# A change to a kernel

A Trainium2 kernel in raw Bass. Each change is traced through the code before it is run; then its result is given, and at the end why.

## The inputs

From the reference program:

~~~python
kernel_name = 'mk_cond_seq_d2_seqx_r4_d7c5d6'
~~~

The reference program's inputs, by name, type and shape:

~~~text
x: float32 [64, 64, 512]
itok_B_17_1546: int32 [64]
itok_B_1_2: int32 [64]
_lenS: int32 [64]
L0_cond_Wq: float32 [512, 512]
L0_cond_Wk: float32 [512, 512]
L0_cond_Wv: float32 [512, 512]
L0_cond_Wp: float32 [512, 512]
L0_cond_bp: float32 [512]
L0_cond_cW1: float32 [512, 2048]
L0_cond_cb1: float32 [2048]
L0_cond_cW2: float32 [2048, 512]
L0_cond_cb2: float32 [512]
L0_cond_mW1: float32 [1024, 2048]
L0_cond_mb1: float32 [2048]
L0_cond_mW2: float32 [2048, 512]
L0_cond_mb2: float32 [512]
L1_cond_W_down: float32 [3, 512, 256]
L1_cond_b_down: float32 [3, 256]
L1_cond_W_up: float32 [3, 256, 512]
L1_cond_b_up: float32 [3, 512]
L1_cond_gamma: float32 [3, 512]
L1_cond_beta: float32 [3, 512]
~~~

## The kernel

This version passes the check below. Parts that the changes do not touch are left out, as marked.

~~~python
from contextlib import ExitStack
import concourse.bass as bass
from concourse import mybir
P = 128
F32 = mybir.dt.float32
F32R = mybir.dt.float32r
I32 = mybir.dt.int32
ALU = mybir.AluOpType
ACT = mybir.ActivationFunctionType
AX_X = mybir.AxisListType.X
B, S, D = 64, 64, 512
H = 4 * D
R, KD = 3, 256
TOK = 512
NT = B * S // TOK
BT = TOK // S
DC = D // P
JH = H // P
NP = TOK // P
SCALE = float(D) ** -0.5
LN_EPS = 1e-5
NS = NT // 2
NQ = JH // 2
OB = (0, 2, 1, 3)
P1, P5, P7, P6, P2, P4, P3 = range(7)
FORM = (0, 2, 4, 5, 1, 3, 6)
BANK = (0, 3, 2, 1, 0, 2, 3)
RHS = ({P1: (0, 1), P2: (2, 3), P3: (6, 7), P5: (8, 9), P7: (10, 11), P6: (12, 13), P4: (4, 5)},
       {P1: (0, 2), P2: (1, 3), P3: (4, 8), P5: (5, 9), P7: (6, 10), P6: (7, 11), P4: (12, 13)})
B12 = (4, 5)
NF = 14
DIFF_A = tuple((k, h) for k in (P5, P7, P6, P4) for h in range(2))
RING = 6
C11, C21, C22, C12 = range(4)
NP_A = 4
QW = 2 * DC + NP_A + 7 * (2 * NQ - 1)
def ring_a(s, i):
    return QW * s + i
def ring_p(s, n):
    return QW * s + 2 * DC + n
def ring_q(Q, k):
    s, r = divmod(Q, 2 * NQ)
    return QW * s + 2 * DC + NP_A + 7 * (r - 1) + k
def nth(Q):
    s, r = divmod(Q, 2 * NQ)
    return (2 * NQ - 1) * s + r
def forms_before(g):
    return (len(DIFF_A) + NF) * (g // 2) + len(DIFF_A) * (g % 2)
PRE_W = (1, 1, 1, 1, 1, 1, 1, 0)
def pre_block(Q, place):
    s, r = divmod(Q, 2 * NQ)
    q = r - NQ
    if s + 1 < NS or q < 0 or place < 3 - PRE_W[q]:
        return None
    return sum(PRE_W[:q]) + place - (3 - PRE_W[q])
LATE = B - 2 * BT
# ... lines 57 to 63 stand in the diff
def program(nc, xT, xk, w1c, w1m, w2c, w2m, wqT, wkT, wvT, wp, bias, target, role,
            wd, wu, bd, bu, gamma, beta, out):
    wa_dram = nc.dram_tensor("wa_blocks", (2 * DC, P, D), F32).ap()
    z_dram = nc.dram_tensor("z_by_batch", (B, P, DC * S), F32).ap()
    cf_dram = nc.dram_tensor("cms", (NT, P, DC, TOK), F32).ap()
    wu_dram = nc.dram_tensor("wu_halves", (2, P, R * (KD // P) * D), F32).ap()
    bd_dram = nc.dram_tensor("bd_halves", (2, R * KD), F32).ap()
    ctx = ExitStack()
    with ctx:
        def sb(name, shape, dt=F32, on=ctx):
            return on.enter_context(nc.sbuf_tensor(name, shape, dt))
        def sem(name):
            return ctx.enter_context(nc.semaphore(name))
        def f32(ap):
            return ap.bitcast(F32)
        def hl(name, shape, on=ctx):
            return sb(name + "_hi", shape, F32R, on), sb(name + "_lo", shape, F32R, on)
        bias_sb = sb("bias_sb", [P, NBIAS])
        ident = sb("ident", [P, P])
        iota_p = sb("iota_p", [P, DC])
        iota_f = sb("iota_f", [P, NSLOT])
        ohb = sb("ohb", [P, DC, B])
        first_t = sb("first_t", [1, NPAIR], I32)
        second_t = sb("second_t", [1, NPAIR], I32)
        role_t = sb("role_t", [1, NPAIR], I32)
        bucol = sb("bucol", [P, R, DC])
        mhalf = sb("mhalf", [P, 1])
        ones2f = sb("ones2f", [P, P])
        ones2 = sb("ones2", [P, P], F32R)
        warm = sb("gelu_table", [P, 1])
        mx = sb("mx", [P, 1])
        nmx = sb("nmx", [P, 1])
        rs = sb("rs", [P, 1])
        rinv = sb("rinv", [P, 1])
        pe_ = sb("p_exp", [P, P])
        pn = sb("p_norm", [P, P])
        tgt_i = sb("tgt_i", [P, B], I32)
        tgt_f = sb("tgt_f", [P, B])
        with ExitStack() as l1_rows:
            gam = sb("gam", [P, R, D], on=l1_rows)
            bet = sb("bet", [P, R, D], on=l1_rows)
            yo = sb("yo", [P, UNROLL, D], on=l1_rows)
            yg = sb("yg", [P, 2, D], on=l1_rows)
        w1_hi, w1_lo = hl("w1", [P, RING, D])
        wr = sb("w1_blocks", [P, 7, D])
        wd_st = wr[:, 0:6, :].rearrange("p (r h) n -> p r (h n)", h=2)
        w2_st = sb("w2_st", [P, 2, D])
        with ExitStack() as at_pre:
            pt_hl = sb("pt_hi_lo", [P, 2, P], F32R, at_pre)
            s_sb = sb("s_sb", [P, S], on=at_pre)
        pre_x = sb("pre_x", [P, TOK])
        pre_hi = sb("pre_hi", [P, TOK], F32R)
        with ExitStack() as sorting:
            role_i = sb("role_i", [B, 1], I32, sorting)
            role_f = sb("role_f", [B, 1], on=sorting)
            batch_f = sb("batch_f", [B, 3], on=sorting)
            group_f = sb("group_f", [B, 1], on=sorting)
            onehot = sb("onehot", [B, NG], on=sorting)
            before = sb("before", [B, B], on=sorting)
# ... lines 123 to 125 left out
            half = sb("half", [B, NG], on=sorting)
            count = sb("count", [B, NG], on=sorting)
# ... lines 128 to 130 left out
            start = sb("start", [B, NG], on=sorting)
            rank_r = sb("rank_r", [B, NG], on=sorting)
            rank = sb("rank", [B, 1], on=sorting)
            slot1 = sb("slot1", [B, NSLOT], on=sorting)
            slots = sb("slots", [1, 3, NPAIR, 2], on=sorting)
            empty = sb("empty", [1, NPAIR, 2], on=sorting)
            fill = sb("fill", [1, 3, NPAIR], on=sorting)
            pick = sb("pick", [1, 3, NPAIR], on=sorting)
        with ExitStack() as l1_small:
            hs = sb("hs", [P, 2, KD], on=l1_small)
            ht_hi, ht_lo = hl("ht", [P, 2, KD], l1_small)
# ... lines 142 to 161 left out
        with ExitStack() as at_af:
            zr = sb("z_rest", [P, DC, TOK], on=at_af)
            zc = sb("z_cms", [P, DC, TOK], on=at_af)
            with ExitStack() as at_l1:
                wd_hi, wd_lo = hl("wd", [P, R, DC, KD], at_l1)
# ... lines 167 to 172 left out
        with ExitStack() as at_l1:
            wu_hi, wu_lo = hl("wu", [P, R, KD // P, D], at_l1)
            z_hi, z_lo = hl("z", [P, 2, DC, P], at_l1)
            brow = sb("brow", [P, R, KD], F32R, at_l1)
# ... lines 177 to 197 left out
        X = [bank(f"x{c}") for c in range(DC)]
        Y = [bank(f"y{c}") for c in range(DC)]
# ... lines 200 to 212 left out
        d_ps, ht_ps, u_ps = Y[0:2], Y[2:4], X
# ... lines 214 to 253 left out
        d_mm, hgelu_s, ht_mm, ht_hi_s, ht_lo_s = sem("down_mm"), sem("down_gelu"), sem("ht_mm"), sem("ht_hi_ready"), sem("ht_lo_ready")
        u_mm, st_s, mv_s, ve_s = sem("up_mm"), sem("stats"), sem("mean_var"), sem("var_eps")
        rstd_s, yg_s, yo_s = sem("rstd"), sem("times_gamma"), sem("row_ready")
        last_a = sem("last_first_stored")
        a_stored = [sem(f"first_stored{k}") for k in range(UNROLL)]
        b_stored = [sem(f"second_stored{k}") for k in range(UNROLL)]
# ... lines 260 to 278 left out
        def _(sp):
# ... lines 280 to 307 left out
                        for part in range(2):
                            sp.dma_start(wr[:, rows, part * (D // 2):(part + 1) * (D // 2)],
                                         w1m[2 * (q + NQ * side) + part].rearrange("p (i n) -> p i n", i=2)
                                         ).then_inc(raw_in, 16)
            def load_w2(Q):
                src = w2m if Q % (2 * NQ) >= NQ else w2c
                for j in range(2):
                    if Q:
                        sp.wait_ge(w2_lo_s, 2 * (Q - 1) + j + 1)
                    sp.dma_start(w2_st[:, j, :], src[Q % NQ + NQ * j]).then_inc(w2_loaded[j], 16)
            for s in range(NS):
                Q0 = 2 * NQ * s
                if s:
                    for i in (6, 7):
                        sp.wait_ge(w1_lo_s, ring_a(s, i - 6) + 1)
                        load_wa(s, i)
                else:
                    sp.wait_ge(wa_stored[0], 16)
                sp.wait_ge(w1_lo_s, ring_a(s, 7) + 1)
                load_blocks(Q0)
                load_w2(Q0)
                sp.wait_ge(w1_lo_s, ring_p(s, NP_A - 1) + 1)
                load_blocks(Q0 + 1)
                for r in range(2 * NQ):
                    Q = Q0 + r
                    if r:
                        load_w2(Q)
                    if r < 2 * NQ - 1:
                        sp.wait_ge(w1_lo_s, ring_q(Q + 1, 5) + 1)
                    if r < 2 * NQ - 2:
                        load_blocks(Q + 2)
                    elif r == 2 * NQ - 2 and s + 1 < NS:
                        sp.wait_ge(wa_stored[1], 16)
                        for i in range(6):
                            load_wa(s + 1, i)
                    elif r == 2 * NQ - 2:
                        sp.dma_start(wd_st, wd.rearrange("p r k n -> p r (k n)")).then_inc(wd_loaded, 16)
                    if r == NQ - 1:
                        for i, c in enumerate(OB):
                            sp.wait_ge(c1_s, DC * s + i + 1)
                            sp.dma_start(cf_dram[2 * s, :, c, :], f1[:, c, :]).then_inc(c1_stored[c], 16)
                        for i, c in enumerate(OB):
                            sp.wait_ge(part_s, 4 * Q + i + 1)
                            sp.dma_start(cf_dram[2 * s + 1, :, c, :], f2[:, c, :]).then_inc(c2_stored[c], 16)
            def store_z(t, tile, stored):
                sp.dma_start(z_dram[t * BT:(t + 1) * BT].rearrange("b p f -> p b f"),
                            tile[:].rearrange("p c n -> p (c n)").rearrange("p (b f) -> p b f", b=BT)
                            ).then_inc(stored, 16)
            def batch_of(table, n):
                return sp.value_load(table[0:1, n:n + 1], min_val=0, max_val=B - 1)
            def load_z(n, slot):
                batches_ = [batch_of(table, n) for table in (first_t, second_t)]
                if n >= 4:
                    sp.wait_ge(zl_s, n - 3)
                    sp.wait_ge(zf_s, n - 3)
                for k, b in enumerate(batches_):
                    sp.dma_start(zs[:, slot, k, :, :].rearrange("p c s -> p (c s)"),
                                 z_dram[bass.ds(b, 1)].rearrange("o p f -> (o p) f")).then_inc(zl[slot], 16)
            def store_second(n, u):
# ... lines 367 to 373 stand in the diff
            sp.wait_ge(sorted_s, 3)
            sp.wait_ge(z1_stored, (NS - 1) * 16)
            sp.wait_ge(z2_stored, (NS - 1) * 16)
            sp.wait_ge(prod[P3], (2 * NQ - 1) * NS)
            sp.wait_ge(pre_stored, 32 * (2 * R + 1))
            load_z(0, 0)
            sp.wait_ge(brow_zero, 1)
            sp.dma_start(f32(brow[0:2]).rearrange("p r n -> p (r n)"), bd_dram).then_inc(row_in, 16)
            load_z(1, 1)
            for n in range(2, 4):
                load_z(n, n)
            for h, half in enumerate((wu_hi, wu_lo)):
                sp.dma_start(f32(half[:]).rearrange("p r k n -> p (r k n)"), wu_dram[h]).then_inc(wu_in, 16)
            sp.dma_start(gam[:], gamma.to_broadcast([P, R, D])).then_inc(gb_loaded, 16)
            sp.dma_start(bet[:], beta.to_broadcast([P, R, D])).then_inc(gb_loaded, 16)
            for n in range(2):
                load_z(n + 4, n)
            def unit(m, u, load):
                if load:
                    load_z(m + 6, (u + 2) % 4)
# ... lines 394 to 400 stand in the diff
                if m == 4:
                    sp.wait_ge(z1_ready, DC * NS)
                    store_z(NT - 2, h2_tile, last_stored[0])
                if m == 4 + 2 * DC:
                    sp.wait_ge(z2_ready, DC * NS)
                    store_z(NT - 1, h1_tile, last_stored[1])
            store_second(NPAIR - 1, NPAIR - 1)
            for u in range(UNROLL):
                sp.wait_ge(b_stored[u], 16 * ((NPAIR - 1 - u) // UNROLL + 1))
        @block.gpsimd
        def _(pool):
            nc.gpsimd.memset(ident[:], 0.0).then_inc(pool_c, 1)
            nc.gpsimd.memset(before[:], 1.0).then_inc(pool_c, 1)
            nc.gpsimd.memset(mhalf[:], -0.5).then_inc(mhalf_s, 1)
            pool.wait_ge(pool_c, 2)
            pool.wait_ge(mhalf_s, 1)
            nc.gpsimd.affine_select(out=ident[:], in_=ident[:], compare_op=ALU.not_equal, fill=1.0,
                                    base=0, pattern=[[-1, P]], channel_multiplier=1).then_inc(pool_c, 1)
            nc.gpsimd.affine_select(out=before[:], in_=before[:], compare_op=ALU.is_gt, fill=0.0,
                                    base=0, pattern=[[1, B]], channel_multiplier=-1).then_inc(pool_c, 1)
            nc.gpsimd.iota(iota_p[:], pattern=[[P, DC]], base=0, channel_multiplier=1,
                           allow_small_or_imprecise_dtypes=True).then_inc(pool_c, 1)
            nc.gpsimd.iota(iota_f[:], pattern=[[1, NSLOT]], base=0, channel_multiplier=0,
                           allow_small_or_imprecise_dtypes=True).then_inc(pool_c, 1)
            nc.gpsimd.iota(even[:], pattern=[[2, B // 2]], base=0, channel_multiplier=0,
                           allow_small_or_imprecise_dtypes=True).then_inc(pool_c, 1)
            def load_x(t):
                pool.dma_start(x_raws[t % 2][:], xT[t]).then_inc(x_in[t % 2], 16)
            def pass_block(b, src, hi, lo):
                if b:
                    pool.wait_ge(pre_stored, 32 * b)
                pool.dma_start(pre_x[:], src).then_inc(pre_in, 16)
                pool.wait_ge(pre_lo_s, b + 1)
                pool.dma_start(hi, f32(pre_hi[:])).then_inc(pre_stored, 16)
                pool.dma_start(lo, pre_x[:]).then_inc(pre_stored, 16)
            def pass_down_bias(b):
                corner = (slice(0, R), slice(0, KD))
                pool.wait_ge(pre_stored, 32 * b)
                pool.dma_start(pre_x[corner], bd.rearrange("o r n -> (o r) n")).then_inc(pre_in, 16)
                pool.wait_ge(pre_lo_s, b + 1)
                for h, half in enumerate((f32(pre_hi[corner]), pre_x[corner])):
                    pool.dma_start(bd_dram[h].rearrange("(r n) -> r n", r=R), half).then_inc(pre_stored, 16)
            def pass_up(b):
                flat = wu.rearrange("p r k n -> p (r k n)")
                for i in range(2 * R):
                    cols = slice(i * D, (i + 1) * D)
                    pass_block(b + i, flat[:, cols], wu_dram[0, :, cols], wu_dram[1, :, cols])
            def store_z(t, tile, stored):
                pool.dma_start(z_dram[t * BT:(t + 1) * BT].rearrange("b p f -> p b f"),
                            tile[:].rearrange("p c n -> p (c n)").rearrange("p (b f) -> p b f", b=BT)
                            ).then_inc(stored, 16)
            for s in range(NS):
                last = (2 * NQ - 1) * (s + 1)
                if s:
                    pool.wait_ge(z2_ready, DC * s)
                    store_z(2 * s - 1, h1_tile, z2_stored)
                pool.wait_ge(form_lo, forms_before(2 * s + 2))
                pool.dma_start(f2[:], xT[2 * s + 1]).then_inc(x2_in, 16)
                if s + 1 == NS:
# ... lines 460 to 485 left out
            def store_first(n, u):
                b = pool.value_load(first_t[0:1, bass.ds(n, 1)], min_val=0, max_val=B - 1)
                dst = out[bass.ds(b, 1)].rearrange("o s d -> (o s) d")
                pool.wait_ge(yo_s, n + 1)
                pool.dma_start(dst, yo[0:S, u % UNROLL, :]).then_inc(a_stored[u % UNROLL], 16)
            inverse_std(0, 0)
            for n in range(NPAIR - 1):
                store_first(n, n)
                inverse_std(n + 1, (n + 1) % 2)
            for u in range(UNROLL):
                pool.wait_ge(a_stored[u], 16 * ((NPAIR - 2 - u) // UNROLL + 1))
# ... lines 497 to 519 left out
        def _(act):
# ... lines 521 to 822 left out
            def gelu_pair(n, slot):
                act.wait_ge(d_mm, n + 1)
                nc.scalar.activation(hs[:, slot, :], d_ps[slot][:, 0:KD], ACT.Gelu).then_inc(hgelu_s, 1)
            def unit(n, u, z, d):
                act.wait_ge(ht_mm, n + 1)
                nc.scalar.copy(ht_hi[:, u % 2, :], ht_ps[u % 2][:, 0:KD]).then_inc(ht_hi_s, 1)
# ... lines 829 to 835 left out
            for n in range(2, NPAIR):
                unit(n, n, n + 2 < NPAIR, n + 1 < NPAIR)
            b = act.value_load(first_t[0:1, NPAIR - 1:NPAIR], min_val=0, max_val=B - 1)
            act.wait_ge(yo_s, NPAIR)
            act.dma_start(out[bass.ds(b, 1)].rearrange("o s d -> (o s) d"),
                          yo[0:S, (NPAIR - 1) % UNROLL, :]).then_inc(last_a, 16)
            act.wait_ge(last_a, 16)
        @block.vector
        def _(dve):
# ... lines 845 to 847 left out
            def split_projection(n, lo, hi, src):
                dve.wait_ge(qw_hi, n + 1)
                nc.vector.tensor_tensor(lo, src, f32(hi), ALU.subtract).then_inc(qw_lo, 1)
            nc.vector.memset(ones2f[:], 1.0).then_inc(ones_s, 1)
            dve.wait_ge(ones_s, 1)
            nc.vector.tensor_copy(ones2[:], ones2f[:]).then_inc(ones_s, 1)
            for k in range(DC):
                split_projection(2 * k, t1[:, 1, k, :], t1[:, 0, k, :], f2[:, k, :])
                split_projection(2 * k + 1, wk_hl[:, 1, k, :], wk_hl[:, 0, k, :], f1[:, k, :])
            for k in range(DC):
                split_projection(2 * DC + 2 * k, wv_hl[:, 1, k, :], wv_hl[:, 0, k, :], h1_tile[:, k, :])
                split_projection(2 * DC + 2 * k + 1, wp_lo[:, k, :], wp_hi[:, k, :], h2_tile[:, k, :])
            def onehot_bias():
                dve.wait_ge(const_in, 32)
                nc.vector.tensor_copy(tgt_f[:], tgt_i[:]).then_inc(const_s, 1)
                dve.wait_ge(const_s, 2)
                for c in range(DC):
                    nc.vector.tensor_scalar(ohb[:, c, :], tgt_f[:], iota_p[:, c:c + 1], bcol(CB2 + c),
                                            ALU.is_equal, ALU.add).then_inc(ohb_s, 1)
            did = [0]
            def link(ins):
                did[0] += 1
                ins.then_inc(sort_v, 1)
                dve.wait_ge(sort_v, did[0])
            def sort_groups():
                dve.wait_ge(sort_in, 16)
                link(nc.vector.tensor_copy(role_f[:], role_i[:]))
                link(nc.vector.tensor_scalar(role_f[:], role_f[:], 0.0, float(R - 1), ALU.max, ALU.min))
                link(nc.vector.tensor_copy(batch_f[:, 0:1], iota_p[0:B, 0:1]))
                link(nc.vector.memset(batch_f[:, 1:2], 1.0))
                link(nc.vector.tensor_copy(batch_f[:, 2:3], role_f[:]))
                link(nc.vector.tensor_scalar(group_f[:], batch_f[:, 0:1], float(LATE), float(R), ALU.is_ge, ALU.mult))
                link(nc.vector.tensor_tensor(group_f[:], group_f[:], role_f[:], ALU.add))
                link(nc.vector.tensor_scalar(onehot[:], iota_f[0:B, 0:NG], group_f[:], None, ALU.is_equal))
            def sort_halves():
                dve.wait_ge(sort_mm, 2)
                link(nc.vector.tensor_scalar(count[:, 0:R], sort_bank[0:B, NG:NG + R], -1.0, None, ALU.add))
                for r in range(NG):
                    if r == R:
                        link(nc.vector.scalar_tensor_tensor(out=spare[:], in0=half[:, 0:R], scalar=-2.0, in1=count[:, 0:R],
                                                            op0=ALU.mult, op1=ALU.add))
                        link(nc.vector.scalar_tensor_tensor(out=count[:, R:NG], in0=spare[:], scalar=1.0,
                                                            in1=sort_bank[0:B, NG + R:2 * NG], op0=ALU.add, op1=ALU.add))
                    link(nc.vector.tensor_scalar(flags[:], even[:], count[:, r:r + 1], None, ALU.is_lt))
                    link(nc.vector.reduce_sum(half[:, r:r + 1], flags[:], AX_X))
            def sort_starts():
                link(nc.vector.memset(start[:, 0:1], 0.0))
                for r in range(1, NG):
                    link(nc.vector.scalar_tensor_tensor(out=start[:, r:r + 1], in0=half[:, r - 1:r], scalar=2.0,
                                                        in1=start[:, r - 1:r], op0=ALU.mult, op1=ALU.add))
            def sort_slots():
                link(nc.vector.tensor_tensor(rank_r[:], sort_bank[0:B, 0:NG], start[:], ALU.add))
                link(nc.vector.scalar_tensor_tensor(out=rank_r[:, R:NG], in0=spare[:], scalar=1.0, in1=rank_r[:, R:NG],
                                                    op0=ALU.add, op1=ALU.add))
                link(nc.vector.scalar_tensor_tensor(out=moved[:], in0=half[:, 0:R], scalar=-2.0,
                                                    in1=sort_bank[0:B, 0:R], op0=ALU.mult, op1=ALU.add))
                link(nc.vector.tensor_scalar(moved[:], moved[:], 0.0, None, ALU.is_ge))
                link(nc.vector.tensor_tensor(shift[:], start[:, R:NG], start[:, 0:R], ALU.subtract))
                link(nc.vector.scalar_tensor_tensor(out=shift[:], in0=half[:, 0:R], scalar=-2.0, in1=shift[:],
                                                    op0=ALU.mult, op1=ALU.add))
                link(nc.vector.tensor_tensor(shift[:], shift[:], moved[:], ALU.mult))
# ... lines 909 to 914 stand in the diff
                link(nc.vector.tensor_copy(slots[:].rearrange("o v n k -> o (v n k)"), slots_bank[0:1, 64:64 + 3 * NSLOT]))
                link(nc.vector.tensor_scalar(empty[:], slots[:, 1], -1.0, 1.0, ALU.mult, ALU.add))
                for v, w in ((0, 0), (2, 1)):
                    link(nc.vector.tensor_scalar(fill[:, w], empty[:, :, 0], slots[:, v, 0, 0:1], None, ALU.mult))
                    link(nc.vector.tensor_tensor(pick[:, w], fill[:, w], slots[:, v, :, 0], ALU.add))
                link(nc.vector.tensor_tensor(fill[:, 2], empty[:, :, 1], pick[:, 0], ALU.mult))
                link(nc.vector.tensor_tensor(pick[:, 2], fill[:, 2], slots[:, 0, :, 1], ALU.add))
                nc.vector.tensor_copy(first_t[:], pick[:, 0]).then_inc(sorted_s, 1)
                nc.vector.tensor_copy(role_t[:], pick[:, 1]).then_inc(sorted_s, 1)
                nc.vector.tensor_copy(second_t[:], pick[:, 2]).then_inc(sorted_s, 1)
            def split_x(s, t, c):
                dve.wait_ge(x_hi_s, (2 * s + t) * DC + c + 1)
                x = xs[t]
                src = (x_raws if s else x_sts)[t][:, c, :]
                nc.vector.tensor_tensor(x[:, 1, c, :], src, f32(x[:, 0, c, :]), ALU.subtract).then_inc(x_lo_s, 1)
            def ring_lo(w, src, cols):
                dve.wait_ge(w1_hi_s, w + 1)
                nc.vector.tensor_tensor(w1_lo[:, w % RING, cols], src, f32(w1_hi[:, w % RING, cols]),
                                        ALU.subtract).then_inc(w1_lo_s, 1)
            def split_a(s, i):
                if s == 0:
                    src = wr[:, i, :] if i < DC else h1_tile[:, i - DC, :]
                else:
                    src = wr[:, i % 6, :]
                ring_lo(ring_a(s, i), src, slice(0, D))
            def split_p(s, n):
                ring_lo(ring_p(s, n), wr[:, n, width(0)], width(0))
            def split_q(Q, k):
                cols = width(Q // NQ)
                ring_lo(ring_q(Q, k), wr[:, FORM[k], cols], cols)
            def split_next(Q, k):
                s, r = divmod(Q, 2 * NQ)
                if r < 2 * NQ - 1:
                    split_q(Q + 1, k)
                elif s + 1 < NS:
                    split_a(s + 1, k)
            def weight_sums(Q):
                cols = width(Q // NQ)
                a11, a12, a21, a22, s3, s2, s4 = [wr[:, k, cols] for k in range(7)]
                dve.wait_ge(raw_in, raw_done(Q))
                done = 4 * (nth(Q) - 1)
                nc.vector.tensor_tensor(s3, a11, a21, ALU.subtract).then_inc(sums_s, 1)
                nc.vector.tensor_tensor(a21, a21, a22, ALU.add).then_inc(sums_s, 1)
                dve.wait_ge(sums_s, done + 2)
                nc.vector.tensor_tensor(s2, a21, a11, ALU.subtract).then_inc(sums_s, 1)
                dve.wait_ge(sums_s, done + 3)
                nc.vector.tensor_tensor(s4, a12, s2, ALU.subtract).then_inc(sums_s, 1)
            def split_w2(Q, j):
                dve.wait_ge(w2_hi_s, 2 * Q + j + 1)
                nc.vector.tensor_tensor(w2_lo[:, j, :], w2_st[:, j, :], f32(w2_hi[:, j, :]),
                                        ALU.subtract).then_inc(w2_lo_s, 1)
            def batches(ap):
                return ap.rearrange("p (b s) -> p b s", s=S)
            def target_bias(t, c):
                return ohb[:, c, t * BT:(t + 1) * BT].unsqueeze(2).to_broadcast([P, BT, S])
            def part(Q, i):
                g, q = divmod(Q, NQ)
                s = g // 2
                bank, c = GB[g % 2][i], OB[i]
                dve.wait_ge(t2_mm, 4 * Q + i + 1)
                if q:
                    dve.wait_ge(part_s, 4 * (Q - 1) + i + 1)
                    ins = nc.vector.tensor_tensor(f2[:, c, :], bank[:], f2[:, c, :], ALU.add)
                elif g % 2:
                    dve.wait_ge(x2_in, 16 * (s + 1))
                    ins = nc.vector.scalar_tensor_tensor(out=f2[:, c, :], in0=bank[:], scalar=bcol(MB2 + c),
                                                         in1=f2[:, c, :], op0=ALU.add, op1=ALU.add)
                else:
# ... lines 983 to 985 left out
                    ins = nc.vector.tensor_tensor(batches(f2[:, c, :]), batches(bank[:]), target_bias(2 * s + 1, c), ALU.add)
                ins.then_inc(part_s, 1)
            def cms1(s, i):
# ... lines 989 to 994 left out
                nc.vector.tensor_tensor(batches(f1[:, c, :]), batches(TB[0][c][:]), target_bias(2 * s, c),
                                        ALU.add).then_inc(c1_s, 1)
            def hidden_lo(Q, which):
# ... lines 998 to 1000 left out
                nc.vector.tensor_tensor(lo, half_f32(gi), f32(hi), ALU.subtract).then_inc(hlo_s, 1)
            def sums_before(Q):
                return 5 * (nth(Q) - 1)
            def sum_p6(Q):
                dve.wait_ge(p1_s, nth(Q))
                dve.wait_ge(prod[P6], nth(Q))
                nc.vector.tensor_tensor(pc[:, Q % 2, :], pc[:, Q % 2, :], GB[Q // NQ % 2][1][:],
                                        ALU.add).then_inc(sum_s, 1)
            def sum_p7(Q):
# ... lines 1010 to 1014 left out
                nc.vector.tensor_tensor(f1[:, 0, :], pc[:, Q % 2, :], GB[Q // NQ % 2][2][:], ALU.add).then_inc(sum_s, 1)
            def block22(Q):
                dve.wait_ge(sum_s, sums_before(Q) + 2)
                dve.wait_ge(prod[P5], nth(Q))
                nc.vector.tensor_tensor(f1[:, 0, :], f1[:, 0, :], GB[Q // NQ % 2][3][:], ALU.add).then_inc(sum_s, 1)
            def block21(Q):
                dve.wait_ge(prod[P4], nth(Q))
                nc.vector.tensor_tensor(f1[:, 1, :], pc[:, Q % 2, :], GB[Q // NQ % 2][2][:], ALU.add).then_inc(sum_s, 1)
            def block12(Q):
                dve.wait_ge(prod[P3], nth(Q))
                nc.vector.tensor_tensor(pc[:, Q % 2, :], pc[:, Q % 2, :], GB[Q // NQ % 2][3][:],
                                        ALU.add).then_inc(sum_s, 1)
            def subtract(k, h):
                b11, b21, b12, b22 = f1[:, h, :], f1[:, h + 2, :], f2[:, h, :], f2[:, h + 2, :]
                out_, in0, in1 = {P5: (b11, b12, b11), P7: (b12, b22, b12), P6: (b22, b22, b11), P4: (b21, b21, b22)}[k]
                nc.vector.tensor_tensor(out_, in0, in1, ALU.subtract).then_inc(diff_s, 1)
            def difference(s, i):
# ... lines 1032 to 1045 left out
                subtract(k, h)
            def difference_a(s, n):
# ... lines 1048 to 1057 left out
                subtract(k, h)
            def form(s, i):
                dve.wait_ge(form_hi, forms_before(2 * s + 1) + i + 1)
                nc.vector.tensor_tensor(c_form[:, i, 1, :], place(*table(1, i)), f32(c_form[:, i, 0, :]),
                                        ALU.subtract).then_inc(form_lo, 1)
            def form_a(s, n):
# ... lines 1064 to 1066 left out
                nc.vector.tensor_tensor(tile[:, 1, :], place(k, h), f32(tile[:, 0, :]), ALU.subtract).then_inc(form_lo, 1)
# ... lines 1068 to 1121 left out
            def row_max(m):
# ... lines 1123 to 1131 left out
                nc.vector.tensor_scalar(nmx[:], mx[:], -SCALE, None, ALU.mult).then_inc(nmx_s, 1)
# ... lines 1133 to 1135 left out
            def split_pre(b):
                if b is not None:
                    dve.wait_ge(pre_hi_s, b + 1)
                    nc.vector.tensor_tensor(pre_x[:].bitcast(F32R), pre_x[:], f32(pre_hi[:]),
                                            ALU.subtract).then_inc(pre_lo_s, 1)
            def split_pt(m):
                dve.wait_ge(pt_hi_s, m + 1)
                nc.vector.tensor_tensor(pt_hl[:, 1], pt_part(s_bank(m)), f32(pt_hl[:, 0]),
                                        ALU.subtract).then_inc(pt_lo_s, 1)
            def split_v(m):
                dve.wait_ge(v_hi_s, m + 1)
                nc.vector.tensor_tensor(v_hl[:, m % 2, 1], X[m % 2][:], f32(v_hl[:, m % 2, 0]),
                                        ALU.subtract).then_inc(v_lo_s, 1)
            def output(m):
                p = m % (2 * NP)
                for h in range(2):
                    dst = (f1, f2)[p // NP][:, 2 * h:2 * h + 2, p % NP * P:(p % NP + 1) * P]
                    dve.wait_ge(o_part, 2 * m + h + 1)
                    nc.vector.tensor_tensor(dst, o_parts(o_bank(h))[:, :, 1], dst, ALU.add).then_inc(o_sum, 1)
            def output_lo(m):
# ... lines 1156 to 1159 left out
                nc.vector.tensor_tensor(part_[:, :, 1], (f1, f2)[t][:, :, cols], f32(part_[:, :, 0]),
                                        ALU.subtract).then_inc(o_lo, 1)
            def query(s, i):
                dve.wait_ge(t_hi_s, 2 * DC * s + i + 1)
                t = ts[i // DC]
                nc.vector.tensor_tensor(t[:, 1, i % DC, :], X[i % 2][:], f32(t[:, 0, i % DC, :]),
                                        ALU.subtract).then_inc(t_lo_s, 1)
            def rest(s, c):
                if c == 0:
                    dve.wait_ge(zr_in, 16 * (s + 1))
                    dve.wait_ge(zc_in, 16 * (s + 1))
                nc.vector.tensor_tensor(zr[:, c, :], zr[:, c, :], zc[:, c, :], ALU.add).then_inc(rest_s, 1)
            def z1_sum(s, c):
                dve.wait_ge(t1_mm, 2 * NQ * (s + 1))
                dve.wait_ge(rest_s, DC * s + c + 1)
                nc.vector.scalar_tensor_tensor(out=zr[:, c, :], in0=TB[1][c][:], scalar=bcol(MB2 + c),
                                               in1=zr[:, c, :], op0=ALU.add, op1=ALU.add).then_inc(z1_s, 1)
# ... lines 1177 to 1182 left out
            def z2_sum(s, c):
# ... lines 1184 to 1186 left out
                nc.vector.tensor_tensor(f2[:, c, :], f2[:, c, :], zc[:, c, :], ALU.add).then_inc(z2_s, 1)
# ... lines 1188 to 1300 left out
                difference(s, 11)
                form(s, 10)
                difference(s, 12)
                form(s, 11)
                difference(s, 13)
                split_q(Q + 1, P3)
                sum_p6(Q + 1)
                sum_p7(Q + 1)
                form(s, 12)
                form(s, 13)
            def stage_m(s):
                for q in range(NQ, 2 * NQ):
                    quad(2 * NQ * s + q)
                tail(2 * NQ * s + 2 * NQ - 1)
            def split_z(n, u):
                dve.wait_ge(zh_s, n + 1)
                pair = (slice(None), u % 2)
                nc.vector.tensor_tensor(z_lo[pair].rearrange("p c (k s) -> p c k s", k=2),
                                        zs[:, u % 4].rearrange("p k c s -> p c k s"),
                                        f32(z_hi[pair]).rearrange("p c (k s) -> p c k s", k=2),
                                        ALU.subtract).then_inc(zl_s, 1)
            sort_groups()
            for j in (0, 2):
                dve.wait_ge(wa_mm, j + 1)
                nc.vector.tensor_copy(wr[:, 0:DC, j * P:(j + 1) * P],
                                      X[j][:].rearrange("p (j n) -> p j n", j=DC)).then_inc(wa_out, 1)
            for c in range(DC):
                split_x(0, 0, c)
            for i in range(DC):
                split_a(0, i)
            sort_halves()
            for j in (0, 2):
                dve.wait_ge(wa_mm, DC + j + 1)
                nc.vector.tensor_copy(h1_tile[:, j, :], Y[j][:]).then_inc(wa_out, 1)
            sort_starts()
            for s in range(NS):
                attention(s)
                stage_c(s)
                stage_m(s)
                if s + 1 < NS:
                    Q = 2 * NQ * (s + 1) - 1
                    for c in range(DC):
                        rest(s, c)
                    for c in range(DC):
                        split_x(s + 1, 0, c)
                    for c in range(DC):
                        z1_sum(s, c)
                    for i in range(DC):
                        part(Q, i)
            s, Q = NS - 1, 2 * NQ * NS - 1
            for j in range(R):
                dve.wait_ge(wd_hi_s, j + 1)
                nc.vector.tensor_tensor(wd_lo[:, j].rearrange("p k n -> p (k n)"), wd_st[:, j, :],
                                        f32(wd_hi[:, j]).rearrange("p k n -> p (k n)"), ALU.subtract).then_inc(wd_lo_s, 1)
            split_z(0, 0)
            part(Q, 0)
            rest(s, 0)
            part(Q, 1)
            z1_sum(s, 0)
# ... lines 1360 to 1368 stand in the diff
            def moments(n, slot):
                nc.vector.bn_aggr(mv[:, slot], st6[:]).then_inc(mv_s, 1)
                dve.wait_ge(mv_s, n + 1)
                nc.vector.tensor_scalar(veps[:, slot:slot + 1], mv[:, slot, 1:2], LN_EPS, None, ALU.add).then_inc(ve_s, 1)
            def of_role(table, r):
                return table[:, bass.ds(r, 1), :].rearrange("p o d -> p (o d)")
            def centre(n, u, r):
                if n == 0:
                    dve.wait_ge(gb_loaded, 32)
                nc.vector.scalar_tensor_tensor(out=yg[:, u % 2, :], in0=u_ps[u % 4][:], scalar=mv[:, u % 2, 0:1],
                                               in1=of_role(gam, r), op0=ALU.subtract, op1=ALU.mult).then_inc(yg_s, 1)
            def scale_shift(n, u, r, reuse):
                if reuse:
                    dve.wait_ge(b_stored[u % 4], (n - u % 4) * (16 // UNROLL))
                dve.wait_ge(yg_s, n + 1)
# ... lines 1384 to 1397 stand in the diff
                if z:
# ... lines 1399 to 1404 stand in the diff
                    z1_sum(s, n + 2)
                elif n < 4:
                    z1_clip(s, 2 * n - 4)
                    z1_clip(s, 2 * n - 3)
                elif n < 4 + DC:
                    z2_sum(s, n - 4)
                elif n < 4 + 2 * DC:
                    z2_clip(s, n - 4 - DC)
            last = NPAIR - 1
            r = dve.value_load(role_t[0:1, last:last + 1], min_val=0, max_val=R - 1)
            stats(last, last)
            dve.wait_ge(st_s, NPAIR)
            moments(last, last % 2)
            centre(last, last, r)
            scale_shift(last, last, r, True)
        @block.tensor
        def _(pe):
            def mm3(ps, w, x, first, last, more=False):
                nc.tensor.matmul(ps, w[0], x[0], start=first, stop=False, skip_group_check=more)
                nc.tensor.matmul(ps, w[0], x[1], start=False, stop=False, skip_group_check=more)
                return nc.tensor.matmul(ps, w[1], x[0], start=False, stop=last, skip_group_check=more)
            def halves(tile, k, cols=slice(None)):
                return tile[:, 0, k, cols], tile[:, 1, k, cols]
            def ring(w, k):
                cols = slice(k * P, (k + 1) * P)
                return w1_hi[:, w % RING, cols], w1_lo[:, w % RING, cols]
            def weight_product(banks, lhs, rhs, ready, at={}):
                for k in range(DC):
                    if k in at:
                        at[k]()
                    if ready + k == 0:
                        for seen, x, y in (((qw_hi, 2), 0, 0), ((qw_lo, 1), 1, 0), ((qw_lo, 2), 0, 1)):
                            pe.wait_ge(*seen)
                            for m in range(DC):
                                nc.tensor.matmul(banks[m][:], lhs[:, x, k, m * P:(m + 1) * P], rhs(k)[y],
                                                 start=x + y == 0, stop=False)
                        continue
                    pe.wait_ge(qw_lo, ready + 2 * k + 2)
                    for m in range(DC):
                        ins = mm3(banks[m][:], halves(lhs, k, slice(m * P, (m + 1) * P)), rhs(k), k == 0, k == DC - 1)
                        if k == DC - 1:
                            ins.then_inc(wa_mm, 1)
            def sort_counts():
                pe.wait_ge(wa_out, DC)
                pe.wait_ge(sort_v, 8)
                nc.tensor.matmul(sort_bank[0:B, 0:NG], before[:], onehot[:], start=True, stop=True).then_inc(sort_mm, 1)
                nc.tensor.matmul(sort_bank[0:B, NG:2 * NG], ones[:], onehot[:], start=True, stop=True).then_inc(sort_mm, 1)
            def sort_gather():
                pe.wait_ge(sort_v, SLOTS_KNOWN)
                for v in range(3):
                    ins = nc.tensor.matmul(slots_bank[0:1, 64 + v * NSLOT:64 + (v + 1) * NSLOT], batch_f[:, v:v + 1],
                                           slot1[:], start=True, stop=True)
                ins.then_inc(sort_mm, 1)
            def query(s, i):
                pe.wait_ge(w1_lo_s, ring_a(s, i % DC) + 1)
                if s == 0 and i < 2:
                    pe.wait_ge(wa_out, DC)
                elif i < 2:
# ... lines 1463 to 1478 left out
            def scores(m):
# ... lines 1480 to 1491 left out
                rest = wide[:, 1]
                for k in range(DC):
                    if k:
                        nc.tensor.matmul(rest, t[:, 1, k, cols], x[:, 0, k, cols], start=False, stop=False)
                    ins = nc.tensor.matmul(wide, t[:, 0, k, cols], x[:, :, k, cols], start=k == 0,
                                           stop=k == DC - 1)
                    if k == 0:
                        nc.tensor.matmul(rest, t[:, 1, k, cols], x[:, 0, k, cols], start=False, stop=False)
# ... lines 1500 to 1503 left out
            def output(m):
# ... lines 1505 to 1507 left out
                if m == 0:
                    pe.wait_ge(sort_v, SLOTS_KNOWN + 1)
# ... lines 1510 to 1700 left out
            def down(n, u, r):
# ... lines 1702 to 1704 left out
                ps = d_ps[u % 2][:, 0:KD]
# ... lines 1706 to 1710 left out
            def turn(n, u):
# ... lines 1712 to 1714 left out
                for k in range(KD // P):
                    ins = nc.tensor.transpose(ht_ps[u % 2][:, k * P:(k + 1) * P], hs[:, u % 2, k * P:(k + 1) * P],
# ... lines 1717 to 1727 left out
            def up(n, u, r):
                if n == 0:
                    pe.wait_ge(wu_in, 32)
                pe.wait_ge(ht_lo_s, n + 1)
                for k in range(KD // P):
                    w = [rows(half[:, :, k, :], r) for half in (wu_hi, wu_lo)]
                    cols = slice(k * P, (k + 1) * P)
                    ins = mm3(u_ps[u % 4][:], (ht_hi[:, u % 2, cols], ht_lo[:, u % 2, cols]), w, False,
                              k == KD // P - 1)
# ... lines 1737 to 1739 left out
            for n in range(NPAIR):
                if n + 1 < NPAIR:
                    r_next = pair_role(n + 1)
                turn(n, n)
                if n + 1 < NPAIR:
# ... lines 1745 to 1747 left out
def kernel(**inputs):
# ... lines 1749 to 1758 left out
    arrays = {
# ... lines 1760 to 1772 left out
        "wd": a["W_down"].reshape(R, DC, P, KD).transpose(2, 0, 1, 3),
        "wu": a["W_up"].reshape(R, KD // P, P, D).transpose(2, 0, 1, 3),
        "bd": a["b_down"].reshape(1, R, KD),
# ... lines 1776 to 1786 left out
~~~

## The check

Each version is built for the chip and then run in the instruction-level simulator with its race detector on. The run must end, and the outputs must be finite and agree with the reference within bounds. A version can fail by a data race, a semaphore race, a deadlock, NaN or inf, wrong values, a read of memory that it has not written, or a refusal by the build. The simulator fills memory that was never written with NaN and refuses most reads of bytes that still belong to an earlier tile.

## Change 1, to the kernel above

~~~diff
--- before.py
+++ after.py
@@ -57,7 +57,7 @@
 NG = 2 * R
 NPAIR = B // 2 + R // 2
 NSLOT = 2 * NPAIR
-SLOTS_KNOWN = 8 + (2 * NG + 3) + NG + 11
+SLOTS_KNOWN = 8 + (2 * NG + 3) + NG + 13
 UNROLL = 4
 CB1, MB1, BP, CB2, MB2 = 0, JH, 2 * JH, 2 * JH + DC, 2 * JH + 2 * DC
 NBIAS = 2 * JH + 3 * DC
@@ -367,7 +367,7 @@
                 b = batch_of(second_t, n)
                 dst = out[bass.ds(b, 1)].rearrange("o s d -> (o s) d")
                 if n == NPAIR - 1:
-                    sp.wait_ge(last_a, 16)
+                    sp.wait_ge(yo_s, NPAIR)
                 else:
                     sp.wait_ge(a_stored[u % UNROLL], 16 * (n // UNROLL + 1))
                 sp.dma_start(dst, yo[S:2 * S, u % UNROLL, :]).then_inc(b_stored[u % UNROLL], 16)
@@ -394,7 +394,7 @@
                 if m:
                     store_second(m - 1, u + UNROLL - 1)
             for m in range(NPAIR):
-                if m == 4 * UNROLL + 1:
+                if m == 4 * UNROLL:
                     sp.wait_ge(last_stored[0], 16)
                     sp.wait_ge(last_stored[1], 16)
                 unit(m, m, m + 6 < NPAIR)
@@ -909,6 +909,9 @@
                 link(nc.vector.tensor_tensor(rank_r[:, 0:R], rank_r[:, 0:R], shift[:], ALU.add))
                 link(nc.vector.tensor_tensor(rank_r[:], rank_r[:], onehot[:], ALU.mult))
                 link(nc.vector.reduce_sum(rank[:], rank_r[:], AX_X))
+                link(nc.vector.tensor_scalar(group_f[:], rank[:], 2.0, float(NSLOT), ALU.is_lt, ALU.mult))
+                link(nc.vector.scalar_tensor_tensor(out=rank[:], in0=group_f[:], scalar=-2.0, in1=rank[:],
+                                                    op0=ALU.add, op1=ALU.add))
                 link(nc.vector.tensor_scalar(slot1[:], iota_f[0:B, :], rank[:], None, ALU.is_equal))
             def sort_pairs():
                 dve.wait_ge(sort_mm, 3)
@@ -1360,9 +1363,6 @@
             part(Q, 2)
             part(Q, 3)
             split_z(1, 1)
-            for c in range(1, DC):
-                rest(s, c)
-            z1_sum(s, 1)
             def stats(n, u):
                 dve.wait_ge(u_mm, n + 1)
                 nc.vector.bn_stats(st6[:], u_ps[u % 4][:]).then_inc(st_s, 1)
@@ -1384,14 +1384,17 @@
                 dve.wait_ge(rstd_s, n + 1)
                 nc.vector.scalar_tensor_tensor(out=yo[:, u % 4, :], in0=yg[:, u % 2, :], scalar=rstd[:, u % 2:u % 2 + 1],
                                                in1=of_role(bet, r), op0=ALU.mult, op1=ALU.add).then_inc(yo_s, 1)
+            def hidden_low(n, u):
+                dve.wait_ge(ht_hi_s, n + 1)
+                nc.vector.tensor_tensor(ht_lo[:, u % 2, :], ht_ps[u % 2][:, 0:KD], f32(ht_hi[:, u % 2, :]),
+                                        ALU.subtract).then_inc(ht_lo_s, 1)
             def unit(n, u, z, tail, reuse):
                 if tail:
                     r = dve.value_load(role_t[0:1, bass.ds(n - 1, 1)], min_val=0, max_val=R - 1)
                     stats(n - 1, u - 1)
                     dve.wait_ge(st_s, n)
-                dve.wait_ge(ht_hi_s, n + 1)
-                nc.vector.tensor_tensor(ht_lo[:, u % 2, :], ht_ps[u % 2][:, 0:KD], f32(ht_hi[:, u % 2, :]),
-                                        ALU.subtract).then_inc(ht_lo_s, 1)
+                if n:
+                    hidden_low(n, u)
                 if tail:
                     moments(n - 1, (u - 1) % 2)
                     centre(n - 1, u - 1, r)
@@ -1399,6 +1402,11 @@
                     split_z(n + 2, u + 2)
                 if tail:
                     scale_shift(n - 1, u - 1, r, reuse)
+            rest(s, 1)
+            hidden_low(0, 0)
+            rest(s, 2)
+            z1_sum(s, 1)
+            rest(s, 3)
             for n in range(NPAIR):
                 unit(n, n, n + 2 < NPAIR, n > 0, n > UNROLL)
                 if n < 2:
~~~

### Trace

1. The diff, hunk by hunk.
 - `SLOTS_KNOWN` ends in `+ 13` instead of `+ 11`; it is a threshold on `sort_v`.
 - In `store_second`, the last pair waits on `yo_s` at NPAIR, not on `last_a`.
 - The sp wait on `last_stored` moves from m = 17 to m = 16.
 - `sort_slots` gains two linked DVE instructions on `group_f` and `rank`.
 - `rest(s, 1..3)` and `z1_sum(s, 1)` leave their place after `split_z(1, 1)`.
 - The `ht_lo` subtraction becomes `hidden_low`, called in `unit` only for n > 0.
 - Before the loop come `rest 1, hidden_low(0, 0), rest 2, z1_sum 1, rest 3`.

2. Constants: R = 3, NG = 6, NPAIR = 33, NSLOT = 66, NT = 8, BT = 8, LATE = 48, NS = 4. Count of links: `sort_groups` 8, `sort_halves` 1 + 12 + 2 = 15, `sort_starts` 6, `sort_slots` 11 before and 13 now. The total is 42, and the constant is 8 + 15 + 6 + 13 = 42. `sort_gather` waits for 42 and PE `output(0)` for 43, the first link of `sort_pairs`. The count agrees.

3. What do the new instructions compute? `tensor_scalar(group_f, rank, 2.0, 66.0, is_lt, mult)` gives 66 for ranks 0 and 1, else 0. Then `(group_f + -2.0) + rank` gives 64 and 65 for ranks 0 and 1, and rank - 2 for the others. This rotates the 66 slots: old pair 0 becomes pair 32, and old pair n becomes n - 1. Values are small integers, exact in fp32. Ranks start at 0, since `before` keeps 1 where column b exceeds row p.

4. Are operands legal and bytes live? `group_f` and `rank` are `[B, 1]` fp32 in SBUF; the forms match earlier ones on this engine. The Trainium skill's VectorE page warns that a same-engine read-after-write needs a semaphore; each `link` waits for its own increment, so `reduce_sum`, the two new lines and `slot1` are ordered. `group_f` was last read by the onehot link. It lies between `batch_f` and `onehot`, both of which are still read later, so a tile laid over it in the meantime would have destroyed these too. This holds.

5. Which pairs need the late tiles? Early groups hold 48 batches; `half[:, 0:R]` is the floor of half the count, and an odd one is moved to the late group. Three counts summing to 48 have at most two odd members, so early pairs number 23 or 24. Old late pairs start at 23 at the soonest; new ones at 22. The load at m is `load_z(m + 6)`: at m = 16 that is pair 22, directly after the new wait. The move by one matches the rotation. Pair 32, now early, is loaded at m = 26.

6. Can the earlier wait hang? `last_stored[1]` is issued at m = 12 on sp, after `z2_ready`. The clips end at DVE unit 11, whose `split_z(13)` needs `load_z(13)`, issued at m = 7. Nothing DVE needs up to there lies behind m = 16. No cycle shows.

7. The last stores: act writes `out` for `first_t[32]` and sp for `second_t[32]`, both after `yo_s` ≥ 33 and unordered with each other. Could both name one batch? Only if the pair has an empty second slot. Pair 32 is old pair 0: ranks 0 and 1. After the move every early group is even, so ranks 0 and 1 are two real batches of one role, whichever early group comes first. The rows are disjoint, as are `yo[0:S]` and `yo[S:2 * S]`.

8. Where does an empty pair go now? Old pair 32, if empty, becomes pair 31, filled from `slots[:, v, 0, 0:1]`, now old pair 1, a full early pair. Its batch and role are consistent, so it rewrites the same values. Its two stores are ordered: `a_stored[3]` ≥ 16 * 8 = 128, counting pairs 3, 7, ..., 31. Against pair 0's store: `scale_shift(4)` waits `b_stored[0]` ≥ 16, and that store followed `a_stored[0]`, so pair 0 landed long before.

9. Counts on `b_stored[0]`: `scale_shift(32)` waits (32 - 0) * 4 = 128, eight completions, before `yo_s` reaches 33. So pair 32's DMA cannot mix its increments with pair 28's. The end wait is 16 * 9. act still waits for `last_a`. Dropping sp's wait loses nothing else.

10. DVE reorder, increments. The order of `rest` remains 0, 1, 2, 3 and of `z1_sum` 0, 1, then 2 after unit 0 and 3 after unit 1. `z1_sum(s, 1)` waits `rest_s` ≥ 4 * 3 + 2 = 14; rests 0 to 2 are already queued before it, giving 15. `z1_sum(3)` needs 16, given by `rest(s, 3)`. `hidden_low` runs once per n: 0 before the loop, 1 to 32 in `unit`. `ht_lo_s` totals agree.

11. Deadlock question: `hidden_low(0)` waits `ht_hi_s` ≥ 1 while rests 2, 3 and `z1_sum` 1 stand behind it. The printed chain is `down(0)`, `gelu_pair(0)` on `d_mm`, `turn(0)`, then act's copy on `ht_mm`. It needs `split_z(0)`, weights and loads, all earlier. sp's `load_z(4)` and `load_z(5)` need `zl_s` 1 and 2, from `split_z(0)` and `(1)`. No printed wait in that chain names `rest_s` beyond 14 or `z1_s`. Act lines 829 to 835 and the issuer of the second `zc` load are left out.

12. PSUM question: `z1_sum(1)` reads `TB[1][1]`, and `u_ps` is X. If `TB[1]` is X, `up(1)` writes X[1] after `ht_lo_s` ≥ 2, from `hidden_low(1)`, which follows `z1_sum(1)` on the in-order VectorE. `up(1)` passes first = False, so some unprinted matmul opens the bank. If that one is held by `split_z(2)` or by `z1_s`, the order survives, since `split_z(2)` comes in unit 0 after `z1_sum(1)`. Only if it were held by `ht_lo_s` ≥ 1 alone would the move expose it; those lines are left out.

13. `hidden_low(0)` reads `ht_ps[0]` = Y[2] and writes `ht_lo[:, 0]`, as before, after the same wait; `part` reads precede it. The neighbours work on `zr`, `zc` and `TB[1][1]`, other tiles, so the swap shares no bytes.

14. Weighing: the rotation, the threshold, the wait at m = 16 and the last store fit one another. The riskiest access is the unordered pair of last stores, closed by `moved` and `half` making old pair 0 full. The remaining doubt is the moved `z1_sum(s, 1)` and `rest` against unprinted PE and act waits; no printed line gives a fault. The forecast is a pass.

Verdict before the run: it passes the check (chance of passing: 80 in 100).

### Result

The version passed the check.

## Why change 1 passed

A near version failed with a data race:

~~~text
RaceCondition: Single-core race (core 0)
WRITE(out) without proper synchronization with prior op WRITE(out) that updates last_first_stored to 16, but this WRITE only waited on last_first_stored >= 0. Both are SDMA packets (numbered per (queue, engine) ring, over the whole run, in the order their producers registered them): prior is packets on HWDGE queue of Activation (qActDynamicHW) engines 0,1,2,3,4,5,6,7,8,9,10,11,12,13,14,15 (#0 on engine 0); current is packets on HWDGE queue of SP (qSPDynamicHW) engines 0,1,2,3,4,5,6,7,8,9,10,11,12,13,14,15 (#502 on engine 0): different DMA queues, and nothing but a waited semaphore orders packe [cut]
[cut]
~~~

From that version to this one:

~~~diff
--- before.py
+++ after.py
@@ -58,5 +58,5 @@
 NPAIR = B // 2 + R // 2
 NSLOT = 2 * NPAIR
-SLOTS_KNOWN = 8 + (2 * NG + 3) + NG + 11
+SLOTS_KNOWN = 8 + (2 * NG + 3) + NG + 13
 UNROLL = 4
 CB1, MB1, BP, CB2, MB2 = 0, JH, 2 * JH, 2 * JH + DC, 2 * JH + 2 * DC
@@ -395,5 +395,5 @@
                     store_second(m - 1, u + UNROLL - 1)
             for m in range(NPAIR):
-                if m == 4 * UNROLL + 1:
+                if m == 4 * UNROLL:
                     sp.wait_ge(last_stored[0], 16)
                     sp.wait_ge(last_stored[1], 16)
@@ -910,4 +910,7 @@
                 link(nc.vector.tensor_tensor(rank_r[:], rank_r[:], onehot[:], ALU.mult))
                 link(nc.vector.reduce_sum(rank[:], rank_r[:], AX_X))
+                link(nc.vector.tensor_scalar(group_f[:], rank[:], 2.0, float(NSLOT), ALU.is_lt, ALU.mult))
+                link(nc.vector.scalar_tensor_tensor(out=rank[:], in0=group_f[:], scalar=-2.0, in1=rank[:],
+                                                    op0=ALU.add, op1=ALU.add))
                 link(nc.vector.tensor_scalar(slot1[:], iota_f[0:B, :], rank[:], None, ALU.is_equal))
             def sort_pairs():
~~~

The riskiest line is `sp.wait_ge(yo_s, NPAIR)`. It leaves the last pair's two stores to `out`, one issued by act and one by sp, without any order between them. That is sound only if `first_t` and `second_t` name different batches for pair 32.

The code decides this. In `sort_pairs`, an empty second slot copies the first (`fill[:, 2]` is `empty[:, :, 1]` times `pick[:, 0]`), and a wholly empty pair takes both from slot 0. Without the rotation, pair 32 is the final pair: with 32 filled pairs it is wholly empty, and with 33 it is a late pair that may be half empty. Both stores can then hit one row block.

The near version's message shows this collision: a WRITE(out) on the SP queue against the Activation store that updates `last_first_stored`, with that semaphore waited only at 0. That version had the same relaxed wait.

The lines that differ send ranks 0 and 1 to slots 64 and 65, so pair 32 is the old pair 0. Early groups have even size after `moved`, so that pair holds two real batches and the rows are disjoint. `SLOTS_KNOWN` grows by 2 for the two added links. That the near run's pair 32 was wholly empty rather than half empty is not printed.

The trace in hindsight. Step 7 decided it: it asked whether the two unordered last stores could name one batch, and closed that with the early groups being even. Step 8 followed the empty pair to position 31, where `a_stored[3]` at 128 orders its two stores.

The recounts hold: 8 + 15 + 6 + 13 = 42 links, eight completions giving 128 on `b_stored[0]`, and `rest_s` at 14. 

Steps 11 and 12 rested on left-out act and PE lines. The pass settles both for the simulator: the moved `rest` and `z1_sum` calls neither hang nor race there. No chip run is shown.

To carry over. When a wait between two stores is dropped, check whether padding can make both name the same destination, and which slot the padded entry now occupies. Here a reordering of slots, not a semaphore, makes the dropped wait safe.
